# Attention values, residual, second norm and router moved one tile later in the five-engine tile pipeline

A Trainium2 kernel in raw Bass, reviewed for correctness before it was run.

## The reference

~~~python
import numpy as np
import jax
import jax.numpy as jnp
def _softmax(x, axis=-1):
    return jax.nn.softmax(x, axis=axis)
def _gelu(x):
    return jax.nn.gelu(x, approximate=True)
def _silu(x):
    return jax.nn.silu(x)
def _sigmoid(x):
    return jax.nn.sigmoid(x)
def _layernorm(x, axis=-1, eps=1e-05):
    m = jnp.mean(x, axis=axis, keepdims=True)
    v = jnp.var(x, axis=axis, keepdims=True)
    return (x - m) / jnp.sqrt(v + eps)
def _scatter_add(tgt, idx, src, axis=0):
    return tgt.at[idx].add(src)
def _segment_sum(src, seg, n):
    return jax.ops.segment_sum(src, seg, n)
kernel_name = 'mk_audio_tower_d1_tok_audfeat512_r4_056e57'
def setup_inputs(seed: int=0):
    np.random.seed(seed)
    _w = jnp.asarray
    def _rec_inputs():
        import jax
        import jax.numpy as jnp
        _rk = jax.random.key(seed)
        x = -0.00190633 + 1.00279 * jax.random.normal(jax.random.fold_in(_rk, 1), (64, 64, 7), jnp.float32)
        return x
    x = _rec_inputs()
    def _L0_tok_setup():
        import jax, jax.numpy as jnp
        import numpy as np
        SIG_DEPTH = 4
        def _outer(a, b):
            return (a[:, :, None] * b[:, None, :]).reshape(a.shape[0], -1)
        key = jax.random.key(seed)
        k1, k2 = jax.random.split(key)
        B, L, Cin = (64, 64, 7)
        out_dim = 128
        C = Cin + 1
        sig_channels = sum((C ** k for k in range(1, SIG_DEPTH + 1)))
        inp = jax.random.normal(k1, (B, L, Cin), dtype=jnp.float32)
        W = jax.random.normal(k2, (out_dim, sig_channels), dtype=jnp.float32) * 0.02
        b = jnp.zeros((out_dim,), dtype=jnp.float32)
        return {'inp': inp, 'W': W, 'b': b}
    _L0_tok_all = _L0_tok_setup()
    _L0_tok_in = {k: v for k, v in _L0_tok_all.items() if k in ('W', 'b')}
    del _L0_tok_all
    def _L0_attn_setup():
        import jax, jax.numpy as jnp
        import numpy as np
        HEADS = 8
        DIM_HEAD = 64
        NEG_MAX = -jnp.finfo(jnp.float32).max
        def _sn_weight(W, u, sigma):
            v = jax.lax.stop_gradient(W @ u)
            v = v / jnp.linalg.norm(v)
            u2 = jax.lax.stop_gradient(W.T @ v)
            u2 = u2 / jnp.linalg.norm(u2)
            v = jax.lax.stop_gradient(v)
            u2 = jax.lax.stop_gradient(u2)
            sig = jnp.einsum('c,cd,d->', v, W, u2)
            return W / sig * sigma
        key = jax.random.key(seed)
        ks = jax.random.split(key, 5)
        dim, inner = (128, HEADS * DIM_HEAD)
        x = jax.random.normal(ks[0], (4, 512, dim), dtype=jnp.float32)
        w_qkv = 0.02 * jax.random.normal(ks[1], (3 * inner, dim), dtype=jnp.float32)
        u_qkv = jax.random.normal(ks[2], (dim,), dtype=jnp.float32)
        u_qkv = u_qkv / jnp.linalg.norm(u_qkv)
        w_out = 0.02 * jax.random.normal(ks[3], (dim, inner), dtype=jnp.float32)
        b_out = jnp.zeros((dim,), dtype=jnp.float32)
        u_out = jax.random.normal(ks[4], (inner,), dtype=jnp.float32)
        u_out = u_out / jnp.linalg.norm(u_out)
        sigma_qkv = jnp.array(1.0, dtype=jnp.float32)
        sigma_out = jnp.array(1.0, dtype=jnp.float32)
        temperature = jnp.log(jnp.array(DIM_HEAD ** (-0.5), dtype=jnp.float32))
        return {'x': x, 'w_qkv': w_qkv, 'u_qkv': u_qkv, 'sigma_qkv': sigma_qkv, 'w_out': w_out, 'b_out': b_out, 'u_out': u_out, 'sigma_out': sigma_out, 'temperature': temperature}
    _L0_attn_all = _L0_attn_setup()
    _L0_attn_in = {k: v for k, v in _L0_attn_all.items() if k in ('w_qkv', 'u_qkv', 'sigma_qkv', 'w_out', 'b_out', 'u_out', 'sigma_out', 'temperature')}
    del _L0_attn_all
    def _L0_ffn_setup():
        import jax, jax.numpy as jnp
        import numpy as np
        E = 8
        K = 1
        D = 128
        I = 512
        B, T = (2, 512)
        key = jax.random.key(seed)
        ks = jax.random.split(key, 7)
        s = 0.02
        x = jax.random.normal(ks[0], (B, T, D), jnp.float32)
        gate_w = jax.random.normal(ks[1], (E, D), jnp.float32) * s
        w1 = jax.random.normal(ks[2], (E, I, D), jnp.float32) * s
        w2 = jax.random.normal(ks[3], (E, D, I), jnp.float32) * s
        w3 = jax.random.normal(ks[4], (E, I, D), jnp.float32) * s
        sw1 = jax.random.normal(ks[5], (I, D), jnp.float32) * s
        sw2 = jax.random.normal(ks[6], (D, I), jnp.float32) * s
        return {'x': x, 'gate_w': gate_w, 'w1': w1, 'w2': w2, 'w3': w3, 'sw1': sw1, 'sw2': sw2}
    _L0_ffn_all = _L0_ffn_setup()
    _L0_ffn_in = {k: v for k, v in _L0_ffn_all.items() if k in ('gate_w', 'w1', 'w2', 'w3', 'sw1', 'sw2')}
    del _L0_ffn_all
    return {'x': x, 'L0_tok_W': _L0_tok_in['W'], 'L0_tok_b': _L0_tok_in['b'], 'L0_attn_w_qkv': _L0_attn_in['w_qkv'], 'L0_attn_u_qkv': _L0_attn_in['u_qkv'], 'L0_attn_sigma_qkv': _L0_attn_in['sigma_qkv'], 'L0_attn_w_out': _L0_attn_in['w_out'], 'L0_attn_b_out': _L0_attn_in['b_out'], 'L0_attn_u_out': _L0_attn_in['u_out'], 'L0_attn_sigma_out': _L0_attn_in['sigma_out'], 'L0_attn_temperature': _L0_attn_in['temperature'], 'L0_ffn_gate_w': _L0_ffn_in['gate_w'], 'L0_ffn_w1': _L0_ffn_in['w1'], 'L0_ffn_w2': _L0_ffn_in['w2'], 'L0_ffn_w3': _L0_ffn_in['w3'], 'L0_ffn_sw1': _L0_ffn_in['sw1'], 'L0_ffn_sw2': _L0_ffn_in['sw2']}
def reference(x, L0_tok_W, L0_tok_b, L0_attn_w_qkv, L0_attn_u_qkv, L0_attn_sigma_qkv, L0_attn_w_out, L0_attn_b_out, L0_attn_u_out, L0_attn_sigma_out, L0_attn_temperature, L0_ffn_gate_w, L0_ffn_w1, L0_ffn_w2, L0_ffn_w3, L0_ffn_sw1, L0_ffn_sw2):
    import jax
    import jax.numpy as jnp
    def _L0_tok_ref(inp, W, b):
        import jax, jax.numpy as jnp
        import numpy as np
        SIG_DEPTH = 4
        def _outer(a, b):
            return (a[:, :, None] * b[:, None, :]).reshape(a.shape[0], -1)
        B, L, Cin = inp.shape
        t = jnp.broadcast_to(jnp.linspace(0.0, 1.0, L, dtype=inp.dtype)[None, :, None], (B, L, 1))
        x = jnp.concatenate([t, inp], axis=-1)
        C = Cin + 1
        d = SIG_DEPTH
        dx = jnp.transpose(x[:, 1:] - x[:, :-1], (1, 0, 2))
        init = tuple((jnp.zeros((B, C ** (k + 1)), x.dtype) for k in range(d)))
        def step(levels, v):
            e = [v]
            for k in range(1, d):
                e.append(_outer(e[-1], v) / (k + 1))
            new = []
            for k in range(d):
                acc = levels[k] + e[k]
                for i in range(k):
                    acc = acc + _outer(levels[i], e[k - 1 - i])
                new.append(acc)
            sig = jnp.concatenate(new, axis=-1)
            return (tuple(new), sig)
        _, sigs = jax.lax.scan(step, init, dx)
        sigs = jnp.transpose(sigs, (1, 0, 2))
        return sigs @ W.T + b
    def _L0_attn_ref(x, w_qkv, u_qkv, sigma_qkv, w_out, b_out, u_out, sigma_out, temperature):
        import jax, jax.numpy as jnp
        import numpy as np
        HEADS = 8
        DIM_HEAD = 64
        NEG_MAX = -jnp.finfo(jnp.float32).max
        def _sn_weight(W, u, sigma):
            v = jax.lax.stop_gradient(W @ u)
            v = v / jnp.linalg.norm(v)
            u2 = jax.lax.stop_gradient(W.T @ v)
            u2 = u2 / jnp.linalg.norm(u2)
            v = jax.lax.stop_gradient(v)
            u2 = jax.lax.stop_gradient(u2)
            sig = jnp.einsum('c,cd,d->', v, W, u2)
            return W / sig * sigma
        b, n, _ = x.shape
        Wq = _sn_weight(w_qkv, u_qkv, sigma_qkv)
        qkv = x @ Wq.T
        q, k, v = jnp.split(qkv, 3, axis=-1)
        def heads(t):
            return t.reshape(b, n, HEADS, DIM_HEAD).transpose(0, 2, 1, 3)
        q, k, v = (heads(q), heads(k), heads(v))
        dots = jnp.einsum('bhid,bhjd->bhij', q, k) * jnp.exp(temperature)
        eye = jnp.eye(n, dtype=bool)
        dots = jnp.where(eye, NEG_MAX, dots)
        attn = jax.nn.softmax(dots, axis=-1)
        out = jnp.einsum('bhij,bhjd->bhid', attn, v)
        out = out.transpose(0, 2, 1, 3).reshape(b, n, HEADS * DIM_HEAD)
        Wo = _sn_weight(w_out, u_out, sigma_out)
        return out @ Wo.T + b_out
    def _L0_ffn_ref(x, gate_w, w1, w2, w3, sw1, sw2):
        import jax, jax.numpy as jnp
        import numpy as np
        E = 8
        K = 1
        D = 128
        I = 512
        B, T = (2, 512)
        xf = x.reshape(-1, D)
        logits = xf @ gate_w.T
        wts, idx = jax.lax.top_k(logits, K)
        wts = jax.nn.softmax(wts, axis=-1)
        comb = jnp.einsum('nke,nk->ne', jax.nn.one_hot(idx, E, dtype=xf.dtype), wts)
        h = jax.nn.silu(jnp.einsum('nd,eid->nei', xf, w1)) * jnp.einsum('nd,eid->nei', xf, w3)
        y = jnp.einsum('nei,edi->nd', h * comb[:, :, None], w2)
        y = y + jax.nn.gelu(xf @ sw1.T, approximate=False) @ sw2.T
        return y.reshape(x.shape)
    h = _L0_tok_ref(x, L0_tok_W, L0_tok_b)
    h = h + _L0_attn_ref(_layernorm(h, axis=-1), L0_attn_w_qkv, L0_attn_u_qkv, L0_attn_sigma_qkv, L0_attn_w_out, L0_attn_b_out, L0_attn_u_out, L0_attn_sigma_out, L0_attn_temperature)
    h = h + _L0_ffn_ref(_layernorm(h, axis=-1), L0_ffn_gate_w, L0_ffn_w1, L0_ffn_w2, L0_ffn_w3, L0_ffn_sw1, L0_ffn_sw2)
    return h
_drawn_inputs = setup_inputs
def setup_inputs(seed=0):
    import zlib
    import numpy as np
    out = dict(_drawn_inputs(seed))
    spreads = {'L0_tok_b': (0.0, 0.8), 'L0_attn_b_out': (0.0, 0.8)}
    factors = {'L0_attn_w_qkv': 4.773,
     'L0_attn_u_qkv': 8.0,
     'L0_attn_w_out': 4.83,
     'L0_attn_u_out': 8.0,
     'L0_ffn_gate_w': 8.0,
     'L0_ffn_w1': 8.0,
     'L0_ffn_w2': 8.0,
     'L0_ffn_w3': 8.0,
     'L0_ffn_sw1': 8.0,
     'L0_ffn_sw2': 8.0}
    for name, (base, spread) in spreads.items():
        noise = np.random.default_rng([zlib.crc32(name.encode()), seed]).standard_normal(out[name].shape)
        drawn = base * np.exp(spread * noise) if base else spread * noise
        out[name] = jnp.asarray(drawn.astype(out[name].dtype))
    for name, factor in factors.items():
        out[name] = (out[name] * factor).astype(out[name].dtype)
    return out
~~~

## The kernel before

This version passed the check below.

Parts that the change does not touch are left out, as marked.

~~~python
from contextlib import ExitStack
import concourse.bass as bass
from concourse import mybir
F32 = mybir.dt.float32
F32R = mybir.dt.float32r
BF16 = mybir.dt.bfloat16
I32 = mybir.dt.int32
U32 = mybir.dt.uint32
ALU = mybir.AluOpType
ACT = mybir.ActivationFunctionType
AX = mybir.AxisListType.X
P = 128
SEQS, LEN, CHANNELS = 64, 64, 8
TILES = SEQS * LEN // P
DIM = 128
HEADS, HEAD_DIM = 8, 64
PAIRS = HEADS // 2
INNER = HEADS * HEAD_DIM
EXPERTS, HIDDEN = 8, 512
HC = HIDDEN // P
SORTED = TILES + EXPERTS - 1
ROW = DIM + 1
C2 = CHANNELS * CHANNELS
C3 = C2 * CHANNELS
FEW = 1 + CHANNELS
LOW = FEW + C2
FEW_STEP = 16
STACKED = C2 + 2 * FEW_STEP + FEW
UC = C3 // P
EPS = 1e-5
NO_TOKEN = 1 << 20
SUM_BANKS = (3, 2, 4, 5)
E2_STEPS = (7, 9, 10, 11)
FIRST_GROUP_STEPS, SECOND_GROUP_STEPS = 13, 16
EXPERT_UNROLL = 8
GROUP = 4
GROUPS = TILES // GROUP
LAST, LAST_BUT_ONE = TILES - 1, TILES - 2
FILL = SORTED // 3
SMALL_STEPS, NORM_STEPS, ROUTE_STEPS = 20, 10, 21
SQUARED_STEP = 6
# ... lines 42 to 45 left out
def build(nc, x_next, x_prev, w_low, w_high, tok_b, wqkv, u_qkv, wout_t, wout, u_out, b_out,
          scalars, gate_t, w13_t, w2_t, sw1_t, sw2_t, square, mask_c, steps, out):
    with ExitStack() as ctx:
        def sb(name, shape, dt=F32):
            return ctx.enter_context(nc.sbuf_tensor(name, shape, dt))
        def sem(name):
            return ctx.enter_context(nc.semaphore(name))
        x2T_dram = nc.dram_tensor("x2_columns", [P, TILES * P], F32, kind="Internal").ap()
        sorted_rows = nc.dram_tensor("sorted_rows", [SORTED * P, ROW], F32, kind="Internal").ap()
# ... lines 55 to 196 left out
        B = [ctx.enter_context(nc.psum_tensor(f"bank{n}", [P, 512], F32)) for n in range(8)]
# ... lines 198 to 249 left out
        def _(sp):
# ... lines 251 to 278 left out
            def by_head(t):
                for hh in range(2):
                    sp.wait_ge(vo_sb, 2 * t + (hh + 1))
                    if hh == 0 and not is_tile(t, 0):
                        sp.wait_ge(att_psum, t)
                    for s in range(2):
                        sp.dma_start(xvp[hh * LEN:(hh + 1) * LEN, s, :, :],
                                     xvo[s * LEN:(s + 1) * LEN, hh, :, :]).then_inc(xv_moved, 16)
            def spill(t):
                sp.wait_ge(x2T_sb, t + 1)
# ... lines 289 to 298 left out
            load_group(1)
            with sp.Fori(2 * GROUP, TILES - 2) as t:
                by_head(t + 1)
                spill(t)
# ... lines 303 to 310 left out
            for g in range(GROUPS):
# ... lines 312 to 317 left out
                if g == GROUPS - 3:
                    sp.wait_ge(scattered, 16 * TILES)
                    for j in range(2):
                        sp.dma_start(rows[:, j, :], sorted_rows[j * P:(j + 1) * P, :]).then_inc(rows_in[j], 16)
            with sp.Fori(2, SORTED - 2, 2) as j:
                for k in range(2):
                    sp.wait_ge(rT_psum, j + (k - 1))
# ... lines 325 to 330 left out
        def _(pool):
            nc.gpsimd.memset(powers[:, 0:1], -0.5).then_inc(powers_set, 1)
            nc.gpsimd.memset(powers[:, 1:2], 0.5).then_inc(powers_set, 1)
            pool.wait_ge(powers_set, 2)
            nc.gpsimd.memset(low_tile[:], 0.0).then_inc(pads_zeroed, 1)
            nc.gpsimd.memset(fill[:, :, 0:DIM], 0.0)
            nc.gpsimd.memset(fill[:, :, DIM:ROW].bitcast(I32), NO_TOKEN).then_inc(filled, 1)
            G = nc.gpsimd
            def by3(t):
                return t[:].rearrange("p (o a c) -> p o a c", o=1, c=CHANNELS)
            def level3(s, first=False):
                if not first:
                    pool.wait_ge(s3_psum, s)
                G.tensor_tensor(by3(e3), spread(low[:, bass.ds(s, 1), 1 + CHANNELS:LOW], 3, [P, 1, C2, CHANNELS]),
                                spread(v[:, bass.ds(s, 1), :], 2, [P, 1, C2, CHANNELS]), ALU.mult) \
                    .then_inc(e3_ready, 1)
            def level3_rest(s, first=False):
                if not first:
                    pool.wait_ge(u4_sb, s)
                G.tensor_tensor(by3(g4), spread(g3[:, bass.ds(s, 1), :], 3, [P, 1, C2, CHANNELS]),
                                spread(vh[:, bass.ds(s, 1), :], 2, [P, 1, C2, CHANNELS]), ALU.mult) \
                    .then_inc(g4_ready, 1)
                pool.wait_ge(e3_hi, s + 1)
                G.tensor_tensor(e3l[:], e3[:], e3h[:].bitcast(F32), ALU.subtract).then_inc(e3_lo, 1)
            def add_channels(s):
                pool.wait_ge(z_sb, 2 * s + 2)
                G.tensor_tensor(z4[:], z[:, 0:4, :], z[:, 4:8, :], ALU.add).then_inc(tree, 1)
                pool.wait_ge(tree, 3 * s + 1)
                G.tensor_tensor(z4[:, 0:2, :], z4[:, 0:2, :], z4[:, 2:4, :], ALU.add).then_inc(tree, 1)
                pool.wait_ge(tree, 3 * s + 2)
                G.tensor_tensor(z1[:], z4[:, 0, :], z4[:, 1, :], ALU.add).then_inc(tree, 1)
            def root(n, done, t):
                pool.wait_ge(done, 3 * t + 3)
                G.tensor_tensor(rstd[:, n, 1:2], rstd[:, n, 0:1], powers[:, 0:1], ALU.pow) \
                    .then_inc(rooted[n], 1)
            def iteration(i, f, u, acc):
                if f:
                    level3(i + 3)
                if acc:
                    root(0, ln1, i + 1)
                if f:
                    level3_rest(i + 3)
                if u:
                    add_channels(i + 2)
                root(1, ln2, i)
            def remainder(out_, x_, hi):
                G.tensor_tensor(out_, x_, hi.bitcast(F32), ALU.subtract).then_inc(w_lo_pool, 1)
            pool.wait_ge(small, 5)
            per = 512 // C2
            for ts in (slice(0, per), slice(per, TILES)):
                shape = [P, ts.stop - ts.start, CHANNELS, CHANNELS]
                G.tensor_tensor(g3[:, ts, :].rearrange("p t (a c) -> p t a c", c=CHANNELS),
                                spread(t4[:, ts, :], 3, shape), spread(v3[:, ts, :], 2, shape), ALU.mult) \
                    .then_inc(g3_outer, 1)
            pool.wait_ge(small, FIRST_GROUP_STEPS)
            level3(0, True)
            level3_rest(0, True)
            pool.wait_ge(w_hi, UC)
            remainder(whigh[:, 1, UC - 1, :], whigh_in[:, UC - 1, :], whigh[:, 0, UC - 1, :])
            level3(1)
            level3_rest(1)
            pool.wait_ge(w_hi, UC + 1)
            lo_rows = slice(0, C2 + FEW)
            remainder(wlow[lo_rows, 1, :], wlow_in[lo_rows, 1, :], wlow[lo_rows, 1, :])
            pool.wait_ge(ld_w, 32)
            pool.wait_ge(ld_sn, 64)
            pool.wait_ge(s2_psum, 4)
            G.tensor_tensor(wu_terms[:, 0:3 * INNER].rearrange("p (c d) -> p c d", d=DIM), wqkv_sb,
                            spread(uq[:], 1, [P, 3 * INNER // P, DIM]), ALU.mult)
            G.tensor_tensor(wu_terms[:, 3 * INNER:], wout_sb, uo, ALU.mult).then_inc(wu_ready, 1)
            add_channels(0)
            level3(2)
            level3_rest(2)
            root(0, ln1, 0)
            pool.wait_ge(norm_step, SQUARED_STEP)
            G.tensor_tensor(fac[:, 2:4], fac[:, 2:4], powers[:, 1:2].to_broadcast([P, 2]), ALU.pow) \
                .then_inc(norm_root, 1)
            pool.wait_ge(small, SMALL_STEPS)
            add_channels(1)
            with pool.Fori(0, TILES - 3) as i:
                iteration(i, True, True, True)
            iteration(TILES - 3, False, True, True)
            iteration(TILES - 2, False, False, True)
            iteration(TILES - 1, False, False, False)
            nc.gpsimd.iota(x2[:, :, DIM:ROW].bitcast(I32), pattern=[[P, TILES], [1, 1]], base=0,
                           channel_multiplier=1).then_inc(ids_written, 1)
            pool.wait_ge(pos_ready, 1)
            pool.wait_ge(x2_kept, TILES)
            pool.wait_ge(ids_written, 1)
            for t in range(TILES):
                nc.gpsimd.indirect_dma_start(
                    out=sorted_rows[:, :], out_offset=bass.IndirectOffsetOnAxis(ap=pos[:, t:t + 1], axis=0),
                    in_=x2[:, t, :], in_offset=None).then_inc(scattered, 16)
            for g in range(GROUPS):
                pool.wait_ge(out_sent[g], 16)
            for j in range(SORTED):
                pool.wait_ge(y_done, j + 1)
                nc.gpsimd.indirect_dma_start(
                    out=out[:, :], out_offset=bass.IndirectOffsetOnAxis(ap=ids[:, j:j + 1], axis=0),
                    in_=y[:, j % 2, :], in_offset=None, bounds_check=TILES * P - 1, oob_is_err=False,
                    compute_op=ALU.add).then_inc(y_sent[j % 2], 16)
            pool.wait_ge(y_sent[0], 16 * ((SORTED + 1) // 2))
            pool.wait_ge(y_sent[1], 16 * (SORTED // 2))
        @block.scalar
        def _(a):
            A = nc.scalar
# ... lines 437 to 444 left out
            def low_features(s, first=False):
                if not first:
                    a.wait_ge(u4_psum, s)
                A.copy(low_tile[:, 0:3 * C2].rearrange("p (n a) -> p n a", n=3),
# ... lines 449 to 455 left out
            def x_hi(t):
                a.wait_ge(xT_psum, t + 1)
                A.copy(xTh[:], B[3][:, 2 * P:3 * P]).then_inc(xT_hi, 1)
                A.copy(xT[:], B[3][:, 2 * P:3 * P]).then_inc(xT_hi, 1)
            def x2_transposed(t, first=False):
                a.wait_ge(x2T_psum, t + 1)
                if not first:
                    a.wait_ge(x2T_sent, 16 * t)
                A.copy(x2t[:], B[4][:, 0:P]).then_inc(x2T_sb, 1)
            def keep_x2(t):
                a.wait_ge(x2_ready, t + 1)
                A.copy(x2[:, bass.ds(t, 1), 0:DIM].rearrange("p o d -> p (o d)"), x2n[:]).then_inc(x2_kept, 1)
            def iteration(i, f, acc, prev=True, second=False):
                for n in range(2):
                    a.wait_ge(g_psum, 2 * i + (n + 1))
                    A.activation(xqk[:, :, 4 * n:4 * n + 4, :],
                                 B[5 + n][:].rearrange("p (s h k) -> p s h k", s=2, h=4),
                                 ACT.Copy, scale=fac[:, 1:2]).then_inc(g_sb, 1)
                for n in range(2):
                    a.wait_ge(vo_psum, 2 * i + (n + 1))
                    if n == 0 and prev:
                        a.wait_ge(xv_moved, 64 * i)
                    A.copy(xvo[:, n, :, :].rearrange("p c d -> p (c d)"), B[7 - 2 * n][:]) \
                        .then_inc(vo_sb, 1)
                if is_tile(i, LAST):
                    x_group_hi(1, 1)
                if f:
                    low_features(i + 3)
                if prev:
                    keep_x2(i - 1)
                if f:
                    level3_hi(i + 3)
                a.wait_ge(shifted, i + 1)
                A.activation(prob[:], prob[:], ACT.Exp).then_inc(exp_done, 1)
                if acc:
                    x_hi(i + 1)
                if is_tile(i, LAST):
                    gelus(0, 0, range(HC - 1, HC))
                a.wait_ge(p_psum, i + 1)
                A.copy(pt[:].rearrange("k c s q -> k (c s q)"), B[6][:]).then_inc(pT_sb, 1)
                if prev:
                    x2_transposed(i - 1, second)
                if f:
                    features_hi(i + 3)
                if is_tile(i, LAST_BUT_ONE):
                    a.wait_ge(tree, 3 * TILES - 2)
                    gelus(0, 0, range(HC - 1))
                if is_tile(i, LAST):
                    gelus(1, 1, range(2))
                    a.wait_ge(up_psum, HC)
                    x_group_hi(2, 0)
# ... lines 507 to 525 left out
            low_features(2)
            x_hi(0)
            features_hi(2)
            a.wait_ge(norm_step, NORM_STEPS)
            a.wait_ge(small, SMALL_STEPS)
            a.wait_ge(fill_sent, 16 * (SORTED // FILL))
            iteration(0, True, True, False)
            a.wait_ge(ld_sw, 32)
            A.copy(sw1[:, 0, :], sw1_in).then_inc(sw_hi, 1)
            iteration(1, True, True, True, True)
            with a.Fori(2, TILES - 3) as i:
                iteration(i, True, True)
            iteration(TILES - 3, False, True)
            def x_group_hi(g, k):
                a.wait_ge(xg_loaded[k], (g - k) * 8 + 16)
                A.copy(xgh[k], xg_in[:, k, :]).then_inc(xg_hi, 1)
            def gelus(g, k, chunks=range(HC)):
                for c in chunks:
                    a.wait_ge(up_psum, g * HC + (c + 1))
                    A.activation(gelu[k][c], B[c][:], ACT.Gelu).then_inc(gelu_done, 1)
            a.wait_ge(y_psum, 2 * TILES)
            x_group_hi(0, 0)
            iteration(TILES - 2, False, True)
            iteration(TILES - 1, False, False)
            keep_x2(TILES - 1)
            x2_transposed(TILES - 1)
            a.wait_ge(att_psum, TILES)
            gelus(1, 1, range(2, HC))
            x_group_hi(3, 1)
            a.wait_ge(ld_w13, 16)
            with a.Fori(2, GROUPS - 3, 2) as g:
                for k in range(2):
                    a.wait_ge(down_psum, g + (k - 1))
                    gelus(g + k, k)
# ... lines 560 to 582 left out
            for j in range(3):
                silu(j + 1, (j + 1) % 2)
                rows_transposed(j + 2, j % 2)
                if j >= 1:
                    result(j - 1, (j - 1) % 2, False)
            with a.Fori(3, SORTED - 3, 2) as i:
                for k in range(2):
                    silu(i + (k + 1), k)
# ... lines 591 to 596 left out
        def _(d):
            V = nc.vector
# ... lines 599 to 660 left out
            def layer_norm(n, done, t, src, dst):
# ... lines 662 to 666 left out
                V.tensor_scalar(rstd[:, n, 0:1], meanvar[:, n, 1:2], EPS, None, ALU.add).then_inc(done, 1)
                def finish():
                    d.wait_ge(rooted[n], t + 1)
                    return V.tensor_scalar(dst, src, meanvar[:, n, 0:1], rstd[:, n, 1:2], ALU.subtract, ALU.mult)
                return finish
            def weigh(s, half, first=False):
                cs = slice(half * 4, half * 4 + 4)
                d.wait_ge(y_psum, 2 * s + (half + 1))
                if half == 0 and not first:
                    d.wait_ge(tree, 3 * s - 2)
                V.tensor_tensor(z[:, cs, :], B[1 + half][:].rearrange("p (c d) -> p c d", c=4),
# ... lines 678 to 698 left out
            def features_lo(s):
# ... lines 700 to 705 left out
                remainder(lowt[rows_, 1, :], B[3][rows_, 3 * P:], lowt[rows_, 1, :], u4_lo)
            def residual(t):
                d.wait_ge(att_psum, t + 1)
                d.wait_ge(h_biased, t + 1)
                V.scalar_tensor_tensor(tile_h(t), B[7][:, 0:DIM], fac[:, 6:7], tile_h(t), ALU.mult, ALU.add) \
                    .then_inc(h2_done, 1)
            def second_norm(t, first=False):
                if not first:
                    d.wait_ge(x2_kept, t)
                    d.wait_ge(x2T_psum, t)
                d.wait_ge(h2_done, t + 1)
                carry()
                finish = layer_norm(1, ln2, t, tile_h(t), x2n[:])
                return lambda: finish().then_inc(x2_ready, 1)
            def keep_logits(t):
                d.wait_ge(lg_psum, t + 1)
                V.tensor_copy(one(logits[:, bass.ds(t, 1), :]), B[4][:, P:P + EXPERTS]).then_inc(lg_sb, 1)
            def x_group_lo(g, k):
                d.wait_ge(xg_hi, g + 1)
                remainder(xgl[k], xg_in[:, k, :], xgh[k], xg_lo)
            def iteration(i, f, u, acc, prev=True):
                if is_tile(i, LAST_BUT_ONE):
                    x_group_lo(0, 0)
                if acc:
                    first_norm(i + 1)
                if is_tile(i, LAST):
                    x_group_lo(1, 1)
                d.wait_ge(s_psum, i + 1)
                sc = B[4][:].rearrange("p (c k) -> p c k", k=LEN)
                V.tensor_reduce(rowmax[:], sc, AX, ALU.max).then_inc(soft, 1)
                d.wait_ge(soft, i + 1)
                V.tensor_tensor(prob[:], sc, spread(rowmax[:], 2, [P, HEADS, LEN]), ALU.subtract) \
                    .then_inc(shifted, 1)
                if acc:
                    first_norm_finish(i + 1)
                d.wait_ge(exp_done, i + 1)
                V.reduce_sum(rinv[:, 0, :], prob[:], axis=AX).then_inc(summed, 1)
                d.wait_ge(summed, 2 * i + 1)
                V.reciprocal(rinv[:, 1, :], rinv[:, 0, :]).then_inc(summed, 1)
                d.wait_ge(summed, 2 * i + 2)
                V.tensor_tensor(prob[:], prob[:], spread(rinv[:, 1, :], 2, [P, HEADS, LEN]), ALU.mult) \
                    .then_inc(normalised, 1)
                if acc:
                    x_lo(i + 1)
                if u:
                    weigh(i + 2, 0)
                if f:
                    level4(i + 3)
                if prev:
                    keep_logits(i - 1)
                residual(i)
                if u:
                    weigh(i + 2, 1)
                finish = second_norm(i, not prev)
                if f:
                    features_lo(i + 3)
                finish()
            features_lo(0)
            after(rest_made)
            add_s2(1)
            assert n_small == SECOND_GROUP_STEPS
            add_s2(2)
            add_s2(3)
            assert n_small == SMALL_STEPS
            d.wait_ge(ld_c, 80)
            V.tensor_copy(ident_b[:], ident).then_inc(consts_cast, 1)
# ... lines 772 to 815 left out
            nstep(V.tensor_tensor(fac[:, 1:2], fac[:, 4:5], fac[:, 4:5], ALU.mult))
            nstep(V.tensor_tensor(fac[:, 1:2], fac[:, 1:2], fac[:, 0:1], ALU.mult))
            nstep(V.tensor_tensor(fac[:, 6:7], fac[:, 4:5], fac[:, 5:6], ALU.mult))
            assert n_norm == NORM_STEPS
            weigh(1, 1)
            features_lo(2)
            iteration(0, True, True, True, False)
            d.wait_ge(sw_hi, 1)
            remainder(sw1[:, 1, :], sw1_in, sw1[:, 0, :], sw_lo)
            with d.Fori(1, TILES - 3) as i:
                iteration(i, True, True, True)
            iteration(TILES - 3, False, True, True)
            iteration(TILES - 2, False, False, True)
            V.memset(zeros[:], 0.0)
            iteration(TILES - 1, False, False, False)
            keep_logits(TILES - 1)
            x_group_lo(2, 0)
            def add_shared(g, k):
                d.wait_ge(down_psum, g + 1)
                hg = h[:, bass.ds(g * GROUP, GROUP), :].rearrange("p t d -> p (t d)")
                V.tensor_tensor(hg, hg, B[5 + k][:], ALU.add).then_inc(added, 1)
            n_route = 0
            def rstep(ins):
                nonlocal n_route
                ins.then_inc(route, 1)
                n_route += 1
                d.wait_ge(route, n_route)
            te = [P, TILES, EXPERTS]
            d.wait_ge(lg_sb, TILES)
            rstep(V.tensor_reduce(best[:, 0, :], logits[:], AX, ALU.max))
            rstep(V.tensor_tensor(pick[:], logits[:], spread(best[:, 0, :], 2, te), ALU.is_equal))
# ... lines 847 to 852 left out
            rstep(V.tensor_tensor_scan(incl[:].rearrange("p e t -> p (e t)"),
                                       tot[:].rearrange("p e t -> p (e t)"), zeros[:], 0.0, ALU.add, ALU.add))
            last = incl[:, :, TILES - 1]
            start, count, ntiles, end_t, base = (rt[:, n, :] for n in range(5))
            V.memset(start[:, 0:1], 0.0)
            rstep(V.tensor_copy(start[:, 1:EXPERTS], last[:, 0:EXPERTS - 1]))
            rstep(V.tensor_tensor(count, last, start, ALU.subtract))
            rstep(V.tensor_tensor(over[:], spread(count, 2, [P, EXPERTS, TILES]),
                                  spread(tile_edges, 1, [P, EXPERTS, TILES]), ALU.is_gt))
# ... lines 862 to 878 left out
            assert n_route == ROUTE_STEPS
            with d.Fori(2, GROUPS - 3, 2) as g:
                for k in range(2):
                    x_group_lo(g + (k + 2), k)
# ... lines 883 to 923 left out
        def _(pe):
            T = nc.tensor
            def mm(out_, lhsT, rhs, start=True, stop=True):
                return T.matmul(out_, lhsT, rhs, start=start, stop=stop)
            def col(c, n=P):
                return slice(c * n, (c + 1) * n)
            def place(hd):
                return hd % 2 * PAIRS + hd // 2
            pe.wait_ge(ld_sq, 16)
            pe.wait_ge(small, 1)
            mm(B[1][:, 0:TILES * CHANNELS], before, v[:].rearrange("p t c -> p (t c)")).then_inc(s1_psum, 1)
            per = 512 // C2
            for n in range(TILES // per):
# ... lines 937 to 939 left out
            def weight_products(banks, left, right):
                for n in range(2):
                    rows_ = slice(n * HEAD_DIM, (n + 1) * HEAD_DIM)
                    for c in range(PAIRS):
                        last = mm(banks[n][:, col(c)], wqkv_sb[rows_, left + c, :], right[rows_, c, :])
                    last.then_inc(ww_psum, 1)
            def norm_columns():
                nq = 3 * INNER // P
                pe.wait_ge(norm_step, 1)
                pe.wait_ge(qkw_sb, 2)
                for c in range(nq):
                    mm(B[6][0:1, 0:DIM], wu[:, c:c + 1], wqkv_sb[:, c, :], c == 0, c == nq - 1)
                mm(B[7][0:1, :], wu[:, nq:nq + 1], wout_sb).then_inc(norm_mm, 1)
            def sum_level3(s):
                pe.wait_ge(e3_lo, s + 1)
                mm(B[0][:], before_r[:], e3h[:], True, False)
                mm(B[0][:], before_r[:], e3l[:], False, True).then_inc(s3_psum, 1)
            def features(s, read=True):
                pe.wait_ge(u4_sb, s + 1)
                for c in range(UC):
                    T.transpose(B[0][:, col(c)], u4[:, col(c)], ident)
                pe.wait_ge(low_ready, 2 * s + 2)
                if read:
                    pe.wait_ge(xT_lo, s - 1)
                T.transpose(B[3][:, 0:P], low_tile[:, 0:P], ident)
                T.transpose(B[3][:, 3 * P:], low_tile[:, P:], ident).then_inc(u4_psum, 1)
            def project(s, lo, hi, first=False):
                if lo == 0:
                    if not first:
                        pe.wait_ge(z_sb, 2 * s)
                    pe.wait_ge(u4_hi, 2 * s + 2)
                    pe.wait_ge(u4_lo, 3 * s + 3)
                for n in range(lo, hi):
                    half_, c = divmod(n, UC + 1)
                    if first:
                        pe.wait_ge(w_lo if c < UC - 1 else w_lo_pool, c + 1 if c < UC - 1 else c - UC + 2)
                    bank, cols = B[1 + half_][:], col(half_, 512)
                    if c < UC:
                        mm(bank, uth[:, c, :], whigh[:, 0, c, cols], c == 0, False)
                        mm(bank, uth[:, c, :], whigh[:, 1, c, cols], False, False)
                        mm(bank, utl[:, c, :], whigh[:, 0, c, cols], False, False)
                    else:
                        mm(bank, lowt[:, 0, :], wlow[:, 0, cols], False, False)
                        mm(bank, lowt[0:STACKED, 1, :], wlow[0:STACKED, 1, cols], False, True).then_inc(y_psum, 1)
            def accumulate(s):
                pe.wait_ge(tree, 3 * s + 3)
                mm(B[3][:, P:P + DIM], upto, z1[:]).then_inc(h_psum, 1)
            def x_columns(t):
                pe.wait_ge(xn_ready, t + 1)
                T.transpose(B[3][:, 2 * P:3 * P], xn[:], ident).then_inc(xT_psum, 1)
            def three(out_, lhs, rhs):
                mm(out_, lhs[0], rhs[0], True, False)
                mm(out_, lhs[0], rhs[1], False, False)
                return mm(out_, lhs[1], rhs[0], False, True)
            def x2_columns(t):
                pe.wait_ge(x2_ready, t + 1)
                T.transpose(B[4][:, 0:P], x2n[:], ident).then_inc(x2T_psum, 1)
            def router(t):
                pe.wait_ge(x2T_sb, t + 1)
                mm(B[4][:, P:P + EXPERTS], x2t[:], gateT[:]).then_inc(lg_psum, 1)
            def up(g, k, chunks=range(HC), first=False):
                pe.wait_ge(xg_lo, g + 1)
                for c in chunks:
                    if not first:
                        pe.wait_ge(gelu_done, g * HC + (c + 1 - HC))
                    three(B[c][:], [sw1[:, n, col(c)] for n in range(2)], (xgh[k], xgl[k])) \
                        .then_inc(up_psum, 1)
            def down(g, k, tiles=range(GROUP), first=False):
                pe.wait_ge(gelu_done, (g + 1) * HC)
                if not first:
                    pe.wait_ge(added, g - 1)
                for t in tiles:
                    for c in range(HC):
                        last = mm(B[5 + k][:, col(t)], gelu[k][c][:, col(t)], sw2[:, c, :],
                                  c == 0, c == HC - 1)
                if GROUP - 1 in tiles:
                    last.then_inc(down_psum, 1)
            def iteration(i, f, u, acc, prev=True):
                x = (xTh[:], xTl[:])
                pe.wait_ge(xT_hi, 2 * i + 2)
                if prev:
                    pe.wait_ge(vo_sb, 2 * i)
                for hd in range(HEADS):
                    by_head = B[5 + hd // 4][:].rearrange("p (s h k) -> p h s k", s=2, h=4)
                    last = mm(by_head[:, hd % 4, :, :], qkw[:, place(hd), :], xT[:])
                    if hd % 4 == 3:
                        last.then_inc(g_psum, 1)
                pe.wait_ge(xT_lo, i + 1)
                if prev:
                    pe.wait_ge(h2_done, i)
                three(B[7][:], x, [vow[:, n, 0:512] for n in range(2)]).then_inc(vo_psum, 1)
                pe.wait_ge(g_sb, 2 * i + 1)
                three(B[5][:], x, [vow[:, n, 512:] for n in range(2)]).then_inc(vo_psum, 1)
                if u:
                    project(i + 2, 0, 1)
                if acc:
                    accumulate(i + 1)
                pe.wait_ge(g_sb, 2 * i + 2)
                T.matmul(B[4][:], ident_b[:], mask[:], start=True, stop=False)
                for s in range(2):
                    last = mm(B[4][col(s, LEN), :], xT[:, col(s, LEN)],
                              xqk[:, s, :, :].rearrange("p h k -> p (h k)"), False, True)
                last.then_inc(s_psum, 1)
                if u:
                    project(i + 2, 1, 5)
                if is_tile(i, LAST_BUT_ONE):
                    pe.wait_ge(z_sb, 2 * TILES)
                    pe.wait_ge(sw_lo, 1)
                    up(0, 0, range(HC - 1), True)
                if is_tile(i, LAST):
                    up(0, 0, range(HC - 1, HC), True)
                    up(1, 1, range(HC - 1))
                if acc:
                    x_columns(i + 1)
                if u:
                    project(i + 2, 5, 8)
                pe.wait_ge(normalised, i + 1)
                for c in range(PAIRS):
                    last = T.transpose(B[6][:, col(c)], prob[:, 2 * c:2 * c + 2, :].rearrange("p h k -> p (h k)"),
                                       ident)
                last.then_inc(p_psum, 1)
                if prev:
                    x2_columns(i - 1)
                if u:
                    project(i + 2, 8, 9)
                if f:
                    sum_level3(i + 3)
                if is_tile(i, LAST):
                    down(0, 0, range(1), True)
                pe.wait_ge(vo_sb, 2 * i + 2)
                pe.wait_ge(xv_moved, 64 * i + 64)
                pe.wait_ge(pT_sb, i + 1)
                for c in range(PAIRS):
                    for s in range(2):
                        last = mm(B[7][col(s, LEN), 0:DIM], pt[:, c, s, :], xvp[:, s, c, :],
                                  c == 0, c == PAIRS - 1)
                last.then_inc(att_psum, 1)
                if prev:
                    router(i - 1)
                if is_tile(i, LAST):
                    down(0, 0, range(1, GROUP), True)
                if u:
                    project(i + 2, 9, 10)
                if f:
                    features(i + 3)
            pe.wait_ge(before_cast, 1)
            sum_level3(0)
            features(0, False)
            pe.wait_ge(ld_w, 32)
            weight_products(B[6:8], PAIRS, wqkv_sb[:, 0:PAIRS, :])
            for lo in (0, UC + 1, UC, 2 * UC + 1):
                if lo == UC + 1:
                    pe.wait_ge(small, SECOND_GROUP_STEPS)
                project(0, lo, lo + (UC if lo % (UC + 1) == 0 else 1), True)
            sum_level3(1)
            features(1, False)
            pe.wait_ge(small, SMALL_STEPS)
            weight_products((B[5], B[4]), 2 * PAIRS, woutT)
            project(1, 0, UC + 1)
            accumulate(0)
            norm_columns()
            sum_level3(2)
            project(1, UC + 1, 8)
            x_columns(0)
            pe.wait_ge(norm_step, 5)
            mm(B[6][:, 256:260], ones, nrm[:]).then_inc(norm_mm, 1)
            project(1, 8, 10)
            features(2)
            pe.wait_ge(consts_cast, 2)
            pe.wait_ge(ww_lo, 2)
            pe.wait_ge(norm_step, 6)
            iteration(0, True, True, True, False)
            with pe.Fori(1, TILES - 3) as i:
                iteration(i, True, True, True)
            iteration(TILES - 3, False, True, True)
            iteration(TILES - 2, False, False, True)
            iteration(TILES - 1, False, False, False)
            pe.wait_ge(lg_sb, TILES - 1)
            x2_columns(TILES - 1)
            up(1, 1, range(HC - 1, HC))
            router(TILES - 1)
            up(2, 0)
            pe.wait_ge(route, 5)
            mm(B[4][:, 0:TILES * EXPERTS], below, oh[:].rearrange("p t e -> p (t e)"))
            mm(B[7][:, 0:TILES * EXPERTS], ones, oh[:].rearrange("p t e -> p (t e)")).then_inc(rank_psum, 1)
            down(1, 1, first=True)
            with pe.Fori(2, GROUPS - 3, 2) as g:
                up(g + 1, 1)
                down(g, 0)
# ... lines 1129 to 1135 left out
            def rows_in_columns(j, k, first=False):
                pe.wait_ge(rows_in[k], (j - k) * 8 + 16)
                if not first:
                    pe.wait_ge(rT_lo, j - 1)
                T.transpose(B[7 * k][:, 0:P], rows[:, k, 0:DIM], ident).then_inc(rT_psum, 1)
            def expert_up(j, k, e, first=False):
                if not first:
                    pe.wait_ge(hid_done, j - 1)
                pe.wait_ge(rT_hi, 2 * j + 2)
                hi, lo, w3 = (w[:, bass.ds(e, 1), cols].rearrange("p o i -> p (o i)") for w, cols in
                              ((w1h, col(0, HIDDEN)), (w1l, col(0, HIDDEN)), (w13, col(1, HIDDEN))))
                mm(B[2 + 2 * k][:], rowsT[:, k, :], w3)
                pe.wait_ge(rT_lo, j + 1)
                three(B[1 + 2 * k][:], (rowsTh[:, k, :], rowsTl[:, k, :]), (hi, lo)).then_inc(eu_psum, 1)
            def hidden_in_columns(j, k, first=False):
                pe.wait_ge(hid_done, j + 1)
                if not first:
                    pe.wait_ge(hT_sb, j)
                for c in range(HC):
                    last = T.transpose(B[5][:, col(c)], hid[:, k, col(c)], ident)
                last.then_inc(hT_psum, 1)
            def expert_down(j, k, e, first=False):
                pe.wait_ge(hT_sb, j + 1)
                if not first:
                    pe.wait_ge(y_done, j)
                for c in range(HC):
                    last = mm(B[6][:, 0:DIM], hidT[:, k, c, :],
                              w2[:, bass.ds(e, 1), c, :].rearrange("p o d -> p (o d)"), c == 0, c == HC - 1)
                last.then_inc(ed_psum, 1)
            pe.wait_ge(pos_ready, 2)
            pe.wait_ge(added, GROUPS)
# ... lines 1167 to 1199 left out
_IN = ["x_next", "x_prev", "w_low", "w_high", "tok_b", "wqkv", "u_qkv", "wout_t", "wout", "u_out",
       "b_out", "scalars", "gate_t", "w13_t", "w2_t", "sw1_t", "sw2_t", "square", "mask_c", "steps"]
def kernel(x, L0_tok_W, L0_tok_b, L0_attn_w_qkv, L0_attn_u_qkv, L0_attn_sigma_qkv, L0_attn_w_out,
# ... lines 1203 to 1254 left out
    args = [nc.dram_tensor(k, arrays[k].shape, F32, kind="ExternalInput").ap() for k in _IN]
    out = nc.dram_tensor("out", (TILES * P, DIM), F32, kind="ExternalOutput").ap()
# ... lines 1257 to 1260 left out
~~~

## The change

The change deepens the software pipeline of the per-tile loop. The probability-times-value product of a tile now runs in the next iteration, after that iteration's scores, so the tensor engine no longer waits at the end of each iteration for the transposed probabilities and the moved values. The residual and second norm follow into the next iteration, and the router, the logit copy and the copy of the normalised row lag two tiles. First and last iterations are peeled, and waits are added where an earlier ordering came for free.

~~~diff
--- before.py
+++ after.py
@@ -362,18 +362,19 @@
             def root(n, done, t):
                 pool.wait_ge(done, 3 * t + 3)
                 G.tensor_tensor(rstd[:, n, 1:2], rstd[:, n, 0:1], powers[:, 0:1], ALU.pow) \
                     .then_inc(rooted[n], 1)
-            def iteration(i, f, u, acc):
+            def iteration(i, f, u, acc, prev=True):
                 if f:
                     level3(i + 3)
                 if acc:
                     root(0, ln1, i + 1)
                 if f:
                     level3_rest(i + 3)
+                if prev:
+                    root(1, ln2, i - 1)
                 if u:
                     add_channels(i + 2)
-                root(1, ln2, i)
             def remainder(out_, x_, hi):
                 G.tensor_tensor(out_, x_, hi.bitcast(F32), ALU.subtract).then_inc(w_lo_pool, 1)
             pool.wait_ge(small, 5)
             per = 512 // C2
@@ -406,13 +407,15 @@
             G.tensor_tensor(fac[:, 2:4], fac[:, 2:4], powers[:, 1:2].to_broadcast([P, 2]), ALU.pow) \
                 .then_inc(norm_root, 1)
             pool.wait_ge(small, SMALL_STEPS)
             add_channels(1)
-            with pool.Fori(0, TILES - 3) as i:
+            iteration(0, True, True, True, False)
+            with pool.Fori(1, TILES - 3) as i:
                 iteration(i, True, True, True)
             iteration(TILES - 3, False, True, True)
             iteration(TILES - 2, False, False, True)
             iteration(TILES - 1, False, False, False)
+            root(1, ln2, TILES - 1)
             nc.gpsimd.iota(x2[:, :, DIM:ROW].bitcast(I32), pattern=[[P, TILES], [1, 1]], base=0,
                            channel_multiplier=1).then_inc(ids_written, 1)
             pool.wait_ge(pos_ready, 1)
             pool.wait_ge(x2_kept, TILES)
@@ -464,9 +467,9 @@
                 A.copy(x2t[:], B[4][:, 0:P]).then_inc(x2T_sb, 1)
             def keep_x2(t):
                 a.wait_ge(x2_ready, t + 1)
                 A.copy(x2[:, bass.ds(t, 1), 0:DIM].rearrange("p o d -> p (o d)"), x2n[:]).then_inc(x2_kept, 1)
-            def iteration(i, f, acc, prev=True, second=False):
+            def iteration(i, f, acc, prev=True, older=True):
                 for n in range(2):
                     a.wait_ge(g_psum, 2 * i + (n + 1))
                     A.activation(xqk[:, :, 4 * n:4 * n + 4, :],
                                  B[5 + n][:].rearrange("p (s h k) -> p s h k", s=2, h=4),
@@ -480,10 +483,10 @@
                 if is_tile(i, LAST):
                     x_group_hi(1, 1)
                 if f:
                     low_features(i + 3)
-                if prev:
-                    keep_x2(i - 1)
+                if prev and older:
+                    keep_x2(i - 2)
                 if f:
                     level3_hi(i + 3)
                 a.wait_ge(shifted, i + 1)
                 A.activation(prob[:], prob[:], ACT.Exp).then_inc(exp_done, 1)
@@ -493,9 +496,9 @@
                     gelus(0, 0, range(HC - 1, HC))
                 a.wait_ge(p_psum, i + 1)
                 A.copy(pt[:].rearrange("k c s q -> k (c s q)"), B[6][:]).then_inc(pT_sb, 1)
                 if prev:
-                    x2_transposed(i - 1, second)
+                    x2_transposed(i - 1, not older)
                 if f:
                     features_hi(i + 3)
                 if is_tile(i, LAST_BUT_ONE):
                     a.wait_ge(tree, 3 * TILES - 2)
@@ -531,9 +534,9 @@
             a.wait_ge(fill_sent, 16 * (SORTED // FILL))
             iteration(0, True, True, False)
             a.wait_ge(ld_sw, 32)
             A.copy(sw1[:, 0, :], sw1_in).then_inc(sw_hi, 1)
-            iteration(1, True, True, True, True)
+            iteration(1, True, True, True, False)
             with a.Fori(2, TILES - 3) as i:
                 iteration(i, True, True)
             iteration(TILES - 3, False, True)
             def x_group_hi(g, k):
@@ -546,8 +549,9 @@
             a.wait_ge(y_psum, 2 * TILES)
             x_group_hi(0, 0)
             iteration(TILES - 2, False, True)
             iteration(TILES - 1, False, False)
+            keep_x2(TILES - 2)
             keep_x2(TILES - 1)
             x2_transposed(TILES - 1)
             a.wait_ge(att_psum, TILES)
             gelus(1, 1, range(2, HC))
@@ -722,9 +726,11 @@
                 V.tensor_copy(one(logits[:, bass.ds(t, 1), :]), B[4][:, P:P + EXPERTS]).then_inc(lg_sb, 1)
             def x_group_lo(g, k):
                 d.wait_ge(xg_hi, g + 1)
                 remainder(xgl[k], xg_in[:, k, :], xgh[k], xg_lo)
-            def iteration(i, f, u, acc, prev=True):
+            def iteration(i, f, u, acc, prev=True, older=True):
+                if prev and older:
+                    keep_logits(i - 2)
                 if is_tile(i, LAST_BUT_ONE):
                     x_group_lo(0, 0)
                 if acc:
                     first_norm(i + 1)
@@ -744,23 +750,24 @@
                 V.reciprocal(rinv[:, 1, :], rinv[:, 0, :]).then_inc(summed, 1)
                 d.wait_ge(summed, 2 * i + 2)
                 V.tensor_tensor(prob[:], prob[:], spread(rinv[:, 1, :], 2, [P, HEADS, LEN]), ALU.mult) \
                     .then_inc(normalised, 1)
+                if prev:
+                    residual(i - 1)
                 if acc:
                     x_lo(i + 1)
+                if prev:
+                    finish = second_norm(i - 1, not older)
                 if u:
                     weigh(i + 2, 0)
                 if f:
                     level4(i + 3)
                 if prev:
-                    keep_logits(i - 1)
-                residual(i)
+                    finish()
                 if u:
                     weigh(i + 2, 1)
-                finish = second_norm(i, not prev)
                 if f:
                     features_lo(i + 3)
-                finish()
             features_lo(0)
             after(rest_made)
             add_s2(1)
             assert n_small == SECOND_GROUP_STEPS
@@ -821,14 +828,19 @@
             features_lo(2)
             iteration(0, True, True, True, False)
             d.wait_ge(sw_hi, 1)
             remainder(sw1[:, 1, :], sw1_in, sw1[:, 0, :], sw_lo)
-            with d.Fori(1, TILES - 3) as i:
+            iteration(1, True, True, True, True, False)
+            with d.Fori(2, TILES - 3) as i:
                 iteration(i, True, True, True)
             iteration(TILES - 3, False, True, True)
             iteration(TILES - 2, False, False, True)
             V.memset(zeros[:], 0.0)
             iteration(TILES - 1, False, False, False)
+            residual(TILES - 1)
+            finish = second_norm(TILES - 1)
+            finish()
+            keep_logits(TILES - 2)
             keep_logits(TILES - 1)
             x_group_lo(2, 0)
             def add_shared(g, k):
                 d.wait_ge(down_psum, g + 1)
@@ -1013,34 +1025,50 @@
                         last = mm(B[5 + k][:, col(t)], gelu[k][c][:, col(t)], sw2[:, c, :],
                                   c == 0, c == HC - 1)
                 if GROUP - 1 in tiles:
                     last.then_inc(down_psum, 1)
-            def iteration(i, f, u, acc, prev=True):
+            def values(t):
+                pe.wait_ge(xv_moved, 64 * t + 64)
+                pe.wait_ge(pT_sb, t + 1)
+                for c in range(PAIRS):
+                    for s in range(2):
+                        last = mm(B[7][col(s, LEN), 0:DIM], pt[:, c, s, :], xvp[:, s, c, :],
+                                  c == 0, c == PAIRS - 1)
+                last.then_inc(att_psum, 1)
+            def iteration(i, f, u, acc, prev=True, older=True):
                 x = (xTh[:], xTl[:])
                 pe.wait_ge(xT_hi, 2 * i + 2)
                 if prev:
                     pe.wait_ge(vo_sb, 2 * i)
+                    pe.wait_ge(pT_sb, i)
                 for hd in range(HEADS):
                     by_head = B[5 + hd // 4][:].rearrange("p (s h k) -> p h s k", s=2, h=4)
                     last = mm(by_head[:, hd % 4, :, :], qkw[:, place(hd), :], xT[:])
                     if hd % 4 == 3:
                         last.then_inc(g_psum, 1)
+                if prev and older:
+                    router(i - 2)
                 pe.wait_ge(xT_lo, i + 1)
-                if prev:
-                    pe.wait_ge(h2_done, i)
+                if prev and older:
+                    pe.wait_ge(h2_done, i - 1)
                 three(B[7][:], x, [vow[:, n, 0:512] for n in range(2)]).then_inc(vo_psum, 1)
                 pe.wait_ge(g_sb, 2 * i + 1)
                 three(B[5][:], x, [vow[:, n, 512:] for n in range(2)]).then_inc(vo_psum, 1)
                 if u:
                     project(i + 2, 0, 1)
                 if acc:
                     accumulate(i + 1)
                 pe.wait_ge(g_sb, 2 * i + 2)
+                if prev and older:
+                    pe.wait_ge(lg_sb, i - 1)
                 T.matmul(B[4][:], ident_b[:], mask[:], start=True, stop=False)
                 for s in range(2):
                     last = mm(B[4][col(s, LEN), :], xT[:, col(s, LEN)],
                               xqk[:, s, :, :].rearrange("p h k -> p (h k)"), False, True)
                 last.then_inc(s_psum, 1)
+                pe.wait_ge(vo_sb, 2 * i + 1)
+                if prev:
+                    values(i - 1)
                 if u:
                     project(i + 2, 1, 5)
                 if is_tile(i, LAST_BUT_ONE):
                     pe.wait_ge(z_sb, 2 * TILES)
@@ -1057,30 +1085,23 @@
                 for c in range(PAIRS):
                     last = T.transpose(B[6][:, col(c)], prob[:, 2 * c:2 * c + 2, :].rearrange("p h k -> p (h k)"),
                                        ident)
                 last.then_inc(p_psum, 1)
-                if prev:
-                    x2_columns(i - 1)
                 if u:
                     project(i + 2, 8, 9)
                 if f:
                     sum_level3(i + 3)
                 if is_tile(i, LAST):
                     down(0, 0, range(1), True)
-                pe.wait_ge(vo_sb, 2 * i + 2)
-                pe.wait_ge(xv_moved, 64 * i + 64)
-                pe.wait_ge(pT_sb, i + 1)
-                for c in range(PAIRS):
-                    for s in range(2):
-                        last = mm(B[7][col(s, LEN), 0:DIM], pt[:, c, s, :], xvp[:, s, c, :],
-                                  c == 0, c == PAIRS - 1)
-                last.then_inc(att_psum, 1)
+                    pe.wait_ge(h2_done, TILES - 1)
+                    values(TILES - 1)
+                if u:
+                    project(i + 2, 9, 10)
                 if prev:
-                    router(i - 1)
+                    x2_columns(i - 1)
                 if is_tile(i, LAST):
                     down(0, 0, range(1, GROUP), True)
-                if u:
-                    project(i + 2, 9, 10)
+                    router(TILES - 2)
                 if f:
                     features(i + 3)
             pe.wait_ge(before_cast, 1)
             sum_level3(0)
@@ -1108,9 +1129,10 @@
             pe.wait_ge(consts_cast, 2)
             pe.wait_ge(ww_lo, 2)
             pe.wait_ge(norm_step, 6)
             iteration(0, True, True, True, False)
-            with pe.Fori(1, TILES - 3) as i:
+            iteration(1, True, True, True, True, False)
+            with pe.Fori(2, TILES - 3) as i:
                 iteration(i, True, True, True)
             iteration(TILES - 3, False, True, True)
             iteration(TILES - 2, False, False, True)
             iteration(TILES - 1, False, False, False)
~~~

## The check

The check is the build for the chip, then a run in the instruction-level simulator with its race detector on. The run must end, and the outputs must be finite and agree with the reference within bounds. The ways it can end:

A. it passes
B. a data race: two accesses to the same memory (SBUF, PSUM or DRAM) that nothing orders, a PSUM bank conflict among them
C. a semaphore race: a wait that different increments can meet, or an increment or clear that is not ordered with a wait and can change what the wait sees
D. deadlock or hang: instructions wait on each other for ever, whether the build finds the cycle, the simulator stops, or the run times out
E. NaN or inf turns up in an output or on the way
F. wrong values: finite, but they differ from the reference by more than the check allows
G. a read of memory that was never written or still holds another tile's data, or an access out of bounds
H. the build refuses the kernel: no space, an operand or instruction that the hardware rules do not allow, or a check of the builder such as low-precision accumulation
I. the chip stops the program with an error

## The review, before the run

Constants: TILES = 32, so LAST = 31. The deferred work is counted first, then each reused buffer.

**Counts.**
- `values`: iterations 1..31 give tiles 0..30, and the LAST branch gives 31. `att_psum` ends at 32.
- `residual` and `second_norm`: tiles 0..30 in the loop, 31 after it.
- `root(1, ln2, ·)`: 0..30, then 31.
- `router` and `keep_logits`: iterations 2..31 give 0..29. Router 30 sits inside LAST and 31 after it; both `keep_logits` follow the loop.
- `keep_x2`: 0..29, then 30 and 31. `x2_columns`: 0..30, then 31.
- The loops that index with `i - 2` start at 2, so no index is negative.

**Bank 7 (least slack).**
- Vo half 0 of tile i is read by the scalar engine. `pe.wait_ge(vo_sb, 2 * i + 1)` precedes `values(i - 1)`.
- The vector engine reads the result in `residual(i - 1)`. The next overwrite is vo(i+1), behind `pe.wait_ge(h2_done, i - 1)` evaluated at i+1, so `h2_done` >= i.
- Iteration 1 skips that wait; bank 7 then holds only vo(0), covered by `vo_sb` >= 2.
- LAST writes values twice; the second is behind `pe.wait_ge(h2_done, TILES - 1)`.

**Bank 6.** The old end-of-iteration wait on `pT_sb` protected it. `pe.wait_ge(pT_sb, i)` now stands before the g products. In LAST, `values(31)` waits for `pT_sb` 32 before `down(1, 1)`.

**Bank 5.** `vo_sb` >= 2i at the iteration's start covers reuse. In LAST, `down(0, 0)` waits for `gelu_done` 4, which the scalar engine reaches after its vo copies.

**Bank 4.**
- `router(i - 2)` waits for `x2T_sb` >= i-1, so the transposed copy has been read.
- Scores(i) wait for `lg_sb` >= i-1, so logits i-2 are saved before the bank is overwritten.
- `x2_columns(i - 1)` follows `normalised` >= i+1, so the scores have been read.
- At the end router 30 waits for `x2T_sb` 31, and `x2_columns(31)` waits for `lg_sb` 31.

**SBUF reuse.**
- `pt`: written after `p_psum` i+1; `values(i - 1)` is earlier in tensor order.
- `xvp`: `by_head(t)` waits for `att_psum` >= t, that is values(t-1). `xvo`: `xv_moved` >= 64i.
- `x2n`: `second_norm(i - 1)` waits for `x2_kept` and `x2T_psum` >= i-1, covering both readers.
- `x2t`: router(i-2) precedes `x2_columns(i - 1)` in tensor order, and the scalar write waits for the latter and for `x2T_sent`.
- `rstd`, `meanvar`: norm 1 of tile t starts after `finish` of t-1, which waited for `rooted`.

**Deadlock.**
- Vector iteration i needs `att_psum` i (after scores), then half 0 of project, `s3_psum`, then `rooted[1]` i. All are produced before the tensor engine blocks on `x2_ready` i.
- Pool runs root 1 before `add_channels(i + 2)`, matching `finish()` before `weigh(i + 2, 1)`; the opposite order on Pool's side would have hung.
- Scores wait on `keep_logits(i - 2)`, which opens the vector iteration and needs only the router just issued.
- Tail: `second_norm(31)` needs `x2_kept` 31, from `keep_x2(30)` after scalar iteration 31, which needs neither `x2_ready` 32 nor `lg_sb` 31.
- Sync engine: `by_head(31)` needs `att_psum` 31, produced in LAST before `values(31)` asks for `xv_moved` 2048.

**Least trusted place.** The omitted sync lines after the loop ending at TILES - 2. If `spill(30)` stood before `by_head(31)` there, LAST would hang, because `x2_columns(30)` now follows `values(31)`. The visible loop has `by_head(t + 1)` first, so this is unlikely. Aliasing of the `gelu` buffers is also out of view, but the tile-31 lifetimes of `pt` and `xvp` still end at `att_psum` 32, which the scalar engine awaits.

**Numerics and build.** Operands, accumulation flags, shapes and dtypes are the same; only order changes.

Chances: A 86%, B 4%, C 1%, D 5%, E 0.5%, F 1.5%, G 0.5%, H 1%, I 0.5%.

Forecast: A

## The result

The version passed the check. It also gave the right result on a Trainium2 chip.

## An earlier try

An earlier version of this change failed with a data race:

~~~text
PsumBankConflict: PSUM bank conflict (core 0): PE WRITE(bank6) and the earlier Activation READ(bank6) both use PSUM bank 6, partitions 0-31, and nothing orders them: the earlier instruction is Activation instruction #39 and engine PE is only synchronized with Activation instructions through #38. Two engines may not access one 2048-byte PSUM bank within the same 32-partition quadrant at the same time, reads included and whether or not their bytes overlap (here partitions 0-127 on Activation and 0-127 on PE): the bank is one single-ported RAM per partition and the hardware does not arbitrate. On trn2 the NEFF runs to completion and NRT reports TRAINIUM_NC_ERROR_TYPE_PSUM_COLLISION (NRT_EXEC_COMPLETED_WITH_ERR, code 1004), a colliding read can return corrupted data and a colliding Activation or DVE write is mostly dropped; measured for every pairing of a PE write, an Activation read or write and a DVE read or write in one block, clean across quadrants and across banks. Order the two with a semaphore wait, or put them on different banks. (neuron-cc's scheduler fences such pairs, in a pass concourse does not run; Tile serializes the accesses to each PSUM bank.)
[cut]
~~~

From that version to this one:

~~~diff
--- before.py
+++ after.py
@@ -1033,18 +1033,19 @@
                     for s in range(2):
                         last = mm(B[7][col(s, LEN), 0:DIM], pt[:, c, s, :], xvp[:, s, c, :],
                                   c == 0, c == PAIRS - 1)
                 last.then_inc(att_psum, 1)
             def iteration(i, f, u, acc, prev=True, older=True):
                 x = (xTh[:], xTl[:])
                 pe.wait_ge(xT_hi, 2 * i + 2)
                 if prev:
                     pe.wait_ge(vo_sb, 2 * i)
+                    pe.wait_ge(pT_sb, i)
                 for hd in range(HEADS):
                     by_head = B[5 + hd // 4][:].rearrange("p (s h k) -> p h s k", s=2, h=4)
                     last = mm(by_head[:, hd % 4, :, :], qkw[:, place(hd), :], xT[:])
                     if hd % 4 == 3:
                         last.then_inc(g_psum, 1)
                 if prev and older:
                     router(i - 2)
                 pe.wait_ge(xT_lo, i + 1)
                 if prev and older:
~~~

## Which parts matter

Each of these was run through the same check:

- the change without its part at lines 366 to 410 (from `def iteration(i, f, u, acc):`) of the kernel before: deadlocked ("DeadlockException: Deadlock detected! / simulate(): machine quiescent with 53 timeline(s) still parked — deadlock: /   core 0 I-1305: parked on SemWait { wait: SyncWait { sync_type: semaphore, id: 181, ant_name: Some("ln1_rooted"), wait_mode: sem_ge_imm, wait_value: Some(3), wait_reg: None }, receive_overhead_ns: 7 }")
- the change without its part at lines 1043 to 1112 (from `if u:`) of the kernel before: read memory that it had not written, or went out of bounds ("RuntimeError: Attempt to read data for sbuf tensor x2t (id: 60) accessed memory that's uninitialized")

## Why

**Bank 6, the place an earlier try lost.** In the scalar stream, `x_hi(i + 1)` stands before the copy `A.copy(pt[:].rearrange("k c s q -> k (c s q)"), B[6][:])`. So the wait `pe.wait_ge(xT_hi, 2 * i + 2)` that opens a tensor iteration says nothing about that copy. Before the change, `pe.wait_ge(pT_sb, i + 1)` at the iteration's end supplied the order. It stood in front of the value product, and the product has now moved behind the next scores. The next g products, which write `B[5 + hd // 4]`, then had nothing to hold them. The earlier try ended in a `PsumBankConflict` between "PE WRITE(bank6)" and "the earlier Activation READ(bank6)". The only difference to this version is `pe.wait_ge(pT_sb, i)` in front of the g products.

**Pool's order.** In the vector engine's iteration i, `first_norm_finish(i + 1)` stands before `second_norm(i - 1)`. In the old Pool order, `root(1, ln2, i)` closes iteration i, before `root(0, ln1, i + 2)` of the next.

With the Pool part left out, take i = 1 on the vector engine. `first_norm_finish(2)` waits for `rooted[0]` >= 3, which Pool gives only in its iteration 1. Pool is still at the end of its iteration 0, in `root(1, ln2, 0)`, waiting for `ln2` >= 3. That count comes from `second_norm(0)`, later in the same vector iteration. The run parked on "ln1_rooted" with value 3, which fits this cycle. In the passing version `root(1, ln2, i - 1)` follows `root(0, ln1, i + 1)`, as the vector engine's order needs.

**The peeled iteration.** With the tensor part from `if u:` left out, the loop starts at 1 with `older` true. There `router(i - 2)` is `router(-1)`, and its wait is `pe.wait_ge(x2T_sb, 0)`, which always holds. The matmul reads `x2t` before the scalar engine's first write, and the run stopped on exactly that tensor. The peeled `iteration(1, True, True, True, True, False)` closes it. That run dropped the value move and the reorder as well; it stopped at the missing peel and shows nothing about the other two.

**Bank 7 (slips not run).**
- At iteration i the bank last held the values of tile i-2, so `pe.wait_ge(h2_done, i - 1)` is the right count. Keeping `h2_done` >= i would hang: that wait stands before `values(i - 1)`, whose product `residual(i - 1)` needs before it can raise `h2_done` to i.
- `pe.wait_ge(vo_sb, 2 * i + 1)` keeps `values(i - 1)` off the half that the scalar engine is still copying.
- In LAST, `pe.wait_ge(h2_done, TILES - 1)` separates `values(30)` from `values(31)`.

**Bank 4 (slips not run).** The scores overwrite the bank that held logits i-2. `pe.wait_ge(lg_sb, i - 1)` orders them after `keep_logits(i - 2)`, which opens the vector iteration and so cannot be stuck behind the scores.

**`x2n` (not run).** `second_norm(i - 1)` waits for `x2_kept` and `x2T_psum` of i-1, so both readers of the previous row are done. The scalar engine's `keep_x2(i - 2)` supplies the first count early enough.

**Not settled.** The sync engine's lines after its loop are left out. The pass shows that they do not hang, not how they are ordered. No run removed the `h2_done`, `vo_sb` or `lg_sb` waits one at a time.

## On a chip

The chip run also gave the right result, so the value check is closed there; whether the later placement saves any time is shown by nothing above. A bank conflict would matter on silicon because, by the PSUM page of the Trainium skill, the hardware does not arbitrate, and reads near the edge of an overlap can come back wrong even without the error. Freedom from that rests on the waits in the code and the race detector more than on one good run.

## The review in hindsight

The forecast was right, and the deciding step is the Bank 6 entry: "The old end-of-iteration wait on `pT_sb` protected it. `pe.wait_ge(pT_sb, i)` now stands before the g products." That is the very line whose absence sank the earlier try.

"The loops that index with `i - 2` start at 2, so no index is negative" is the second good step; the run without the tensor part fell to exactly that index.

The Pool entry is sound for a swap on Pool's side, but names a different cycle from the one a run showed. That swap, `add_channels(i + 2)` in front of `root(1, ln2, i - 1)`, was not run. The run that kept the old Pool order stopped earlier in the vector stream, at `first_norm_finish(2)`, because Pool still asked for the second norm of tile i instead of i - 1. The review checked the order of `root` 1 against `add_channels`, but did not spell out the order of `root` 0 against `root` 1 across two trips.

The least trusted place, the sync lines after the loop, was a fair choice, since they cannot be read above; the pass clears them of a hang.

## What to carry to other kernels

When a block of work moves to a later trip, list every access that its old waits ordered by accident, and check what still orders each one, with the count worked out anew where a wait is added; here a wait in front of a matmul also guarded another bank's reuse. The PSUM page of the Trainium skill says to guard by bank and quadrant, so look at every reader and writer of the bank, not only the moved one. Check by how many trips the matching step on each engine has to move (here the second norm and its root moved by one, while `x2_columns` and `x2_transposed` kept their index), and compare the order of the handshakes across two trips. Check the first trip of each lagged index: a wait for a count of zero always holds and can let an unwritten buffer be read.
